# A change to a kernel

A Trainium2 kernel in raw Bass. Each change is traced through the code before it is run; then its result is given, and at the end why.

## The inputs

From the reference program:

~~~python
kernel_name = 'mk_decoder_postln_d2_seqx_r4_54d250'
~~~

The reference program's inputs, by name, type and shape:

~~~text
x: float32 [4, 1024, 256]
ctx_768: float32 [4, 77, 192]
L0_attn_w_attn: float32 [256, 768]
L0_attn_b_attn: float32 [768]
L0_attn_la_attn: float32 [256, 16]
L0_attn_lb_attn: float32 [16, 768]
L0_attn_w_proj: float32 [256, 256]
L0_attn_b_proj: float32 [256]
L0_attn_la_proj: float32 [256, 16]
L0_attn_lb_proj: float32 [16, 256]
L0_attn_kv_scale: float32 []
L0_attn_kv_zero_point: float32 []
L0_xattn_Wq: float32 [256, 256]
L0_xattn_bq: float32 [256]
L0_xattn_Wk: float32 [192, 256]
L0_xattn_bk: float32 [256]
L0_xattn_Wv: float32 [192, 256]
L0_xattn_bv: float32 [256]
L0_xattn_Wo: float32 [256, 256]
L0_xattn_bo: float32 [256]
L0_ffn_w1: float32 [1024, 256]
L0_ffn_conv_w: float32 [1024, 1, 3]
L0_ffn_conv_b: float32 [1024]
L0_ffn_w2: float32 [256, 1024]
L1_attn_A: float32 [64]
L1_attn_B_w: float32 [64, 256]
L1_attn_B_b: float32 [64]
L1_attn_C_w: float32 [256, 64]
L1_attn_C_b: float32 [256]
L1_attn_D_w: float32 [256, 256]
L1_attn_D_b: float32 [256]
L1_xattn_Wq: float32 [256, 1024]
L1_xattn_Wk: float32 [192, 1024]
L1_xattn_Wv: float32 [192, 1024]
L1_xattn_Wo: float32 [1024, 256]
L1_xattn_bo: float32 [256]
L1_ffn_ln1_g: float32 [256]
L1_ffn_ln1_b: float32 [256]
L1_ffn_w1: float32 [1024, 256]
L1_ffn_b1: float32 [1024]
L1_ffn_ln2_g: float32 [1024]
L1_ffn_ln2_b: float32 [1024]
L1_ffn_w2: float32 [256, 1024]
L1_ffn_b2: float32 [256]
~~~

## The kernel

This version passes the check below. Parts that the changes do not touch are left out, as marked.

~~~python
from contextlib import ExitStack
import numpy as np
import concourse.bass as bass
from concourse import mybir
from concourse.alu_op_type import AluOpType as ALU
F32 = mybir.dt.float32
BF16 = mybir.dt.bfloat16
ACT = mybir.ActivationFunctionType
AX = mybir.AxisListType
B, S, D = 4, 1024, 256
P = 128
NT = B * S // P
NC = S // P
KD = D // P
H0, DH0 = 16, 16
NCTX, DC = 77, 192
HID = 1024
KH = HID // P
STATE = 64
RANK = 16
LORA_SCALE = 2.0
SC = H0 * NCTX
VR, VN = 112, SC // 112
BANK = 512
MAGIC = 1.5 * 2.0 ** 23
# ... lines 26 to 28 left out
def landed(i, n):
    return 16 * (i // n + 1)
class Stage:
    def __init__(self, nc, name):
        self.nc, self.name, self.held = nc, name, []
    def sems(self, names):
        got = [self.nc.alloc_semaphore(f"{self.name}_{n}") for n in names.split()]
        self.held += got
        return got
    def slots(self, name, n):
        return self.sems(" ".join(f"{name}{u}" for u in range(n)))
# ... lines 40 to 43 left out
def decoder(nc, A, out):
    V, G, C, T, SP = nc.vector, nc.gpsimd, nc.scalar, nc.tensor, nc.sync
    top = ExitStack()
    def sb(ctx, name, shape, dt=F32):
        return ctx.enter_context(nc.sbuf_tensor(name, shape, dt))
    def ring(ctx, name, n, shape, dt=F32):
        return [sb(ctx, f"{name}{u}", shape, dt) for u in range(n)]
    PS = top.enter_context(nc.psum_tensor("PS", [P, 8 * BANK], F32))
    def bank(i, n=1):
        return PS[:, i * BANK:(i + n) * BANK]
    X = sb(top, "X", [P, NT, D])
# ... lines 55 to 58 left out
    x_rows = A["x"].rearrange("b s d -> (b s) d")
# ... lines 60 to 63 left out
    def row(name):
        return A[name].partition_broadcast(P)
    def transposes(src, dst, n):
        idm = identb if src.dtype == BF16 else ident
        for i in range(n):
            last = T.transpose(dst[:, i * P:(i + 1) * P], src[:, i * P:(i + 1) * P], idm[:, :])
        return last
    class Norm:
        def __init__(self, st, ctx, name, width, n=4):
            self.n, self.k, self.w = n, -(-width // BANK), min(BANK, width)
            self.six = ring(ctx, f"{name}_six", n, [P, 2, 6])
            self.mv, self.ve = ring(ctx, f"{name}_mv", n, [P, 2]), ring(ctx, f"{name}_ve", n, [P, 1])
            self.rs = ring(ctx, f"{name}_rs", n, [P, 1])
            self.stats_done, self.aggr_done, self.ve_done, self.rstd_done = st.sems(
                f"{name}_stats {name}_aggr {name}_ve {name}_rstd")
        def dve_stats(self, i, src):
            six = self.six[i % self.n]
            for h in range(self.k):
                V.bn_stats(six[:, h, :], src[:, h * self.w:(h + 1) * self.w]).then_inc(self.stats_done, 1)
        def dve_moments(self, i):
            u = i % self.n
            V.wait_ge(self.stats_done, self.k * (i + 1))
            V.bn_aggr(self.mv[u][:, :], self.six[u][:, 0:self.k, :].rearrange("p a b -> p (a b)")).then_inc(self.aggr_done, 1)
            V.wait_ge(self.aggr_done, i + 1)
            V.tensor_scalar(self.ve[u][:, :], self.mv[u][:, 1:2], EPS, None, ALU.add).then_inc(self.ve_done, 1)
        def pool_rstd(self, i):
            u = i % self.n
            G.wait_ge(self.ve_done, i + 1)
            G.tensor_tensor(self.rs[u][:, :], self.ve[u][:, :], neghalf[:, :], ALU.pow).then_inc(self.rstd_done, 1)
        def dve_apply(self, i, dst, src):
            u = i % self.n
# ... lines 95 to 102 stand in the diff
        def dve_max(self, i, src):
            V.tensor_reduce(self.amax[i % self.n][:, :], src, AX.X, ALU.max, apply_absolute_value=True).then_inc(self.max_done, 1)
        def dve_clip(self, i):
# ... lines 106 to 111 stand in the diff
            V.reciprocal(self.qs[u][:, :], self.amax[u][:, :]).then_inc(self.inv_done, 1)
        def dve_factor(self, i):
            u = i % self.n
# ... lines 115 to 121 stand in the diff
            return V.tensor_scalar(dst, tmp, MAGIC, None, ALU.subtract)
    st = Stage(nc, "init")
    i_zero, i_ident = st.sems("zero ident")
    def pool_init():
        G.memset(ident[:, :], 0.0).then_inc(i_zero, 1)
        G.wait_ge(i_zero, 1)
        G.affine_select(out=ident[:, :], in_=ident[:, :], compare_op=ALU.not_equal, fill=1.0,
                        base=0, pattern=[[-1, P]], channel_multiplier=1).then_inc(i_ident, 1)
    def dve_init():
        V.memset(ones[:, :], 1.0)
        V.memset(neghalf[:, :], -0.5)
# ... lines 133 to 150 left out
    def project_qkv():
        ctx, st = ExitStack(), Stage(nc, "qkv")
        w, bias = sb(ctx, "wqkv", [P, KD, 3 * D]), sb(ctx, "bqkv", [P, 3 * D])
        la, laT, lb = ring(ctx, "la", 2, [P, KD, RANK]), ring(ctx, "laT", 2, [RANK, D]), ring(ctx, "lb", 2, [RANK, 3 * D])
        xs, xT, kvf = ring(ctx, "xs", 4, [P, D]), ring(ctx, "xT", 4, [P, D]), ring(ctx, "kvf", 4, [P, 2 * D])
        kv_in, lora_in0, lora_in1, bias_in, kv_step, la_turned, la_ready, lora_made, w_ready = st.sems(
# ... lines 157 to 159 left out
        tr, xT_done, mm, y_done, clip_done, round_done, bias_ready = st.sems("tr xT mm y clip round bias_ready")
# ... lines 161 to 163 left out
        def sp():
            SP.dma_start(kvs[:, 0:1], A["L0_attn_kv_scale"].partition_broadcast(P)).then_inc(kv_in, 16)
            SP.dma_start(zp[:, :], A["L0_attn_kv_zero_point"].partition_broadcast(P)).then_inc(kv_in, 16)
            for f, (w_, w_name, la_name, lb_name, n, _) in enumerate(folds):
                SP.dma_start(la[f][:, :, :], A["L0_attn_" + la_name].rearrange("(k p) n -> p k n", p=P)).then_inc(lora_in[f], 16)
                SP.dma_start(lb[f][:, 0:n], A["L0_attn_" + lb_name]).then_inc(lora_in[f], 16)
                SP.dma_start(w_[:, :, :], A["L0_attn_" + w_name].rearrange("(k p) n -> p k n", p=P)).then_inc(lora_in[f], 16)
            SP.dma_start(bias[:, :], row("L0_attn_b_attn")).then_inc(bias_in, 16)
            SP.dma_start(bp[:, :], row("L0_attn_b_proj")).then_inc(bias_in, 16)
            for i in range(NT):
                if i >= 4:
                    SP.wait_ge(tr, i - 3)
                SP.dma_start(xs[i % 4][:, :], x_rows[tokens(i), :]).then_inc(x_in[i % 4], 16)
        def pe():
# ... lines 178 to 182 left out
            for f, (_, _, _, _, n, b0) in enumerate(folds):
                T.wait_ge(la_ready, f + 1)
                for j, (k, c, m) in enumerate(pieces(n)):
                    T.matmul(bank(b0 + j)[:, 0:m], laT[f][:, k * P:(k + 1) * P], lb[f][:, c:c + m],
                             start=True, stop=True).then_inc(lora_made, 1)
            T.wait_ge(w_ready, 6)
            for j in range(NT + 1):
                if j >= 1:
# ... lines 191 to 199 left out
                    last.then_inc(mm, 1)
                if j < NT:
                    T.wait_ge(x_in[j % 4], landed(j, 4))
                    if j >= 4:
                        T.wait_ge(xT_done, j - 3)
                    transposes(xs[j % 4], bank(j % 4), KD).then_inc(tr, 1)
        def act():
# ... lines 207 to 209 left out
            for i in range(NT):
                C.wait_ge(tr, i + 1)
                if i >= 4:
                    C.wait_ge(mm, i - 3)
                C.copy(xT[i % 4][:, :], bank(i % 4)[:, 0:D]).then_inc(xT_done, 1)
        def dve():
# ... lines 216 to 219 left out
            V.tensor_scalar(kvs[:, 2:3], kvs[:, 2:3], MAGIC, MAGIC, ALU.add, ALU.subtract).then_inc(kv_step, 1)
# ... lines 221 to 226 left out
            V.tensor_scalar(bias[:, 0:D], bias[:, 0:D], kvs[:, 0:1], None, ALU.mult).then_inc(bias_ready, 1)
            V.tensor_scalar(bias[:, D:], bias[:, D:], kvs[:, 1:2], zp[:, :], ALU.mult, ALU.add).then_inc(bias_ready, 1)
# ... lines 229 to 235 left out
            for j in range(NT + 2):
                if j >= 2:
                    i = j - 2
                    f = kvf[i % 4]
                    V.wait_ge(clip_done, i + 1)
                    V.tensor_scalar(f[:, :], f[:, :], MAGIC, MAGIC, ALU.add, ALU.subtract).then_inc(round_done, 1)
# ... lines 242 to 244 left out
                if 1 <= j <= NT:
# ... lines 246 to 248 left out
                    V.wait_ge(mm, i + 1)
                    V.scalar_tensor_tensor(pair_view(Q, i), acc[:, 0:D].rearrange("p (h d) -> p h d", d=32), kvs[:, 0:1],
                                           bias[:, 0:D].rearrange("p (h d) -> p h d", d=32), ALU.mult, ALU.add)
                    V.scalar_tensor_tensor(f[:, :], acc[:, D:3 * D], kvs[:, 1:2], bias[:, D:], ALU.mult, ALU.add).then_inc(y_done, 1)
                    V.wait_ge(y_done, i + 1)
                    V.tensor_scalar(f[:, :], f[:, :], 0.0, 255.0, ALU.max, ALU.min).then_inc(clip_done, 1)
# ... lines 255 to 260 left out
    def self_attention():
        ctx, st = ExitStack(), Stage(nc, "attn")
# ... lines 263 to 274 left out
        m_zero, m_made, ready = st.sems("m_zero m_made ready")
        KE_done, vone_done, split, KT_tr, KT_done, QT1_tr, QT1_done, s_done, m_done, neg, QT2_tr, QT2_done = st.sems(
            "KE vone split KT_tr KT QT1_tr QT1 s m neg QT2_tr QT2")
        t_done, e_done, pv_done, OT_done, O_tr, fin = st.sems("t e pv OT O_tr fin")
# ... lines 279 to 285 left out
        def pe():
            def scores(i, j):
                e, at = j // NB, 0
                buf, rows = bank(j % 2), slice(64 * e, 64 * e + 48)
# ... lines 290 to 305 left out
            def by_key(i, j):
                e, at = j % 2, 0
                buf, rows = bank(3 + j % 3), slice(64 * e, 64 * e + 51)
# ... lines 309 to 503 left out
    class Cross:
        def __init__(self, layer):
            self.L = f"L{layer}_xattn_"
            self.narrow = layer == 0
            self.dh = 16 if self.narrow else 64
            self.nblk, self.hb = H0 * self.dh // P, P // self.dh
            self.wdt, self.inner = self.hb * NCTX, H0 * self.dh
            self.meets = [(i, j) for i in range(VN) for j in range(self.nblk)
                          if j * self.wdt < (i + 1) * VR and (j + 1) * self.wdt > i * VR]
            self.ctx = ph = ExitStack()
            L, nblk = self.L, self.nblk
            self.bo, self.hm, self.bcol = sb(ph, L + "bo", [P, D]), sb(ph, L + "hm", [P, self.hb]), sb(ph, L + "bcol", [P, 3, nblk])
            if self.narrow:
                self.KX = sb(ph, L + "KX", [P, nblk, B, self.wdt])
                self.VB = sb(ph, L + "VB", [VR, len(self.meets), B, P])
                self.wq = sb(ph, L + "wq", [P, KD, self.inner])
                self.wo = sb(ph, L + "wo", [P, nblk, D])
            else:
                self.M = sb(ph, L + "M", [P, KD, B, SC])
                self.VW = sb(ph, L + "VW", [VR, VN, B, D])
# ... lines 524 to 542 left out
            ctx_s, wk = sb(pre, L + "ctx", [NCTX, B, DC]), sb(pre, L + "wk", [P, 2, inner])
# ... lines 544 to 727 left out
    def cross_layer0(XQ, RS):
        x = Cross(0)
        x.prepare()
        ctx, st = x.ctx, Stage(nc, "cross0")
        wdt, nblk, bo, bcol = x.wdt, x.nblk, x.bo, x.bcol
        cx, oT = ring(ctx, "cx", 2, [P, D]), ring(ctx, "c_oT", 2, [P, D])
        xT, qT, aT = ring(ctx, "d_xT", 2, [P, D]), ring(ctx, "d_qT", 2, [P, D]), ring(ctx, "d_aT", 2, [P, D])
        xb, s = ring(ctx, "d_xb", 4, [P, D]), ring(ctx, "d_s", 4, [P, SC])
# ... lines 736 to 750 left out
        def on(i):
            return 0 <= i < NT
# ... lines 753 to 757 left out
        def pe():
            tb = bank(3)[:, D:2 * D].bitcast(BF16)
            for j in range(LAST + 1):
# ... lines 761 to 792 left out
                if on(f):
# ... lines 794 to 798 left out
                    transposes(X[:, f, :], bank(3), KD).then_inc(d_tr, 1)
# ... lines 800 to 830 left out
        def dve():
            V.memset(XQ[:, :, :, 0:W:W - 1], 0.0)
            V.memset(RS[:, :, 0:W:W - 1], 0.0)
            for j in range(LAST + 1):
                p, sc, c, q, o = j - 5, j - 4, j - 1, j - 8, j - 6
                if on(p):
                    V.wait_ge(d_exp, p + 1)
                    V.tensor_reduce(den[p % 4][:, :], by_head(s[p % 4][:, :]), AX.X, ALU.add).then_inc(d_den, 1)
# ... lines 839 to 849 left out
                if on(sc):
                    V.wait_ge(d_clip, sc + 1)
                    V.tensor_reduce(mx[sc % 4][:, :], by_head(s[sc % 4][:, :]), AX.X, ALU.max).then_inc(d_mx, 1)
                    V.wait_ge(d_mx, sc + 1)
                    V.tensor_sub(by_head(s[sc % 4][:, :]), by_head(s[sc % 4][:, :]), over_keys(mx[sc % 4])).then_inc(d_sub, 1)
                if on(c):
                    V.wait_ge(c_y, c + 1)
                    nC.dve_stats(c, cx[c % 2])
                    nC.dve_moments(c)
                if on(q):
                    V.wait_ge(d_xn, q + 1)
                    qE.dve_max(q, X[:, q, :])
                    qE.dve_clip(q)
                if on(c):
                    nC.dve_apply(c, X[:, c, :], cx[c % 2][:, :]).then_inc(c_xn, 1)
                if on(q):
                    qE.dve_inverse(q)
                    qE.dve_factor(q)
                    qE.dve_scale(q, et[q % 2][:, :], X[:, q, :])
# ... lines 869 to 871 left out
                    qE.dve_round(q, eq[q % 2][:, :], et[q % 2][:, :]).then_inc(e_xq, 1)
                    V.tensor_copy(dsc[q % 2][:, :], qE.amax[q % 4][:, :].broadcast_to([P, P])).then_inc(e_ds, 1)
                if on(o):
                    V.wait_ge(d_mm, o + 1)
                    V.wait_ge(d_xb, o + 1)
                    V.tensor_add(xb[o % 4][:, :], bank(7)[:, 0:D], xb[o % 4][:, :]).then_inc(d_y, 1)
                    V.wait_ge(d_y, o + 1)
                    nD.dve_stats(o, xb[o % 4])
                    nD.dve_moments(o)
                    nD.dve_apply(o, X[:, o, :], xb[o % 4][:, :]).then_inc(d_xn, 1)
        def act():
            tb = bank(3)[:, D:2 * D].bitcast(BF16)
            for j in range(LAST + 1):
                e, c, sc, f, o, p = j - 9, j - 1, j - 4, j - 3, j - 6, j - 5
                if on(e):
                    at = (e // B) * P + 1
                    C.wait_ge(e_bc, e + 1)
                    C.copy(XQ[:, :, e % B, at:at + P], tb[:, 0:D].rearrange("p (k n) -> p k n", k=KD)).then_inc(e_xqT, 1)
                    C.copy(RS[:, e % B, at:at + P], bank(3)[:, 0:P]).then_inc(e_rsb, 1)
                if on(c):
                    C.wait_ge(c_tr, c + 1)
                    C.copy(oT[c % 2][:, :], bank(7)[:, 0:D]).then_inc(c_oT, 1)
                if on(f):
                    C.wait_ge(d_tr, f + 1)
                    C.copy(xT[f % 2][:, :], bank(3)[:, 0:D]).then_inc(d_xT, 1)
                if on(o):
                    C.wait_ge(d_o, o + 1)
                    C.copy(aT[o % 2][:, :], bank(7)[:, 0:D]).then_inc(d_aT, 1)
                if on(f):
# ... lines 901 to 903 left out
                    for q in range(nblk):
                        last = C.activation(qT[f % 2][:, q * P:(q + 1) * P], bank(3)[:, q * P:(q + 1) * P], ACT.Identity,
                                            bias=bcol[:, 0, q:q + 1], scale=1.0)
# ... lines 907 to 910 left out
                if on(p):
# ... lines 912 to 914 left out
                    C.copy(pT[p % 2][:, :], PS[0:VR, 4 * BANK:4 * BANK + VN * P]).then_inc(d_pT, 1)
        def pool():
            for j in range(LAST + 1):
                p, c, a, f, o = j - 5, j - 1, j, j - 3, j - 6
                if on(p):
                    G.wait_ge(d_rden, p + 1)
                    G.tensor_tensor(by_head(s[p % 4][:, :]), by_head(s[p % 4][:, :]), over_keys(den[p % 4]), ALU.mult).then_inc(d_p, 1)
                if on(a):
                    G.wait_ge(x_in[a % 2], landed(a, 2))
                    G.tensor_tensor(cx[a % 2][:, :], cx[a % 2][:, :], bp[:, :], ALU.add).then_inc(c_xb, 1)
                if on(c):
                    nC.pool_rstd(c)
                if on(f):
                    G.wait_ge(c_xn, f + 1)
                    if f >= 4:
                        G.wait_ge(d_xn, f - 3)
                    G.tensor_tensor(xb[f % 4][:, :], X[:, f, :], bo[:, :], ALU.add).then_inc(d_xb, 1)
                if on(o):
                    nD.pool_rstd(o)
        sp()
        pe()
        dve()
        act()
        pool()
# ... lines 939 to 945 stand in the diff
        def prepare(self):
            name, rows, cols, wT, scale = self.name, self.rows, self.cols, self.wT, self.scale
            kr, kc = rows // P, cols // P
            pre, st = ExitStack(), Stage(nc, name)
            w, wb = sb(pre, name + "_w", [P, kr, cols]), sb(pre, name + "_wb", [P, kr, cols], BF16)
            part, inv = sb(pre, name + "_part", [P, 1]), sb(pre, name + "_inv", [P, 1])
            w_in, summed, total, step, rounded, turned, copied = st.sems("w_in summed total step rounded turned copied")
            def sp():
                SP.dma_start(w[:, :, :], self.dram.rearrange("(k p) n -> p k n", p=P)).then_inc(w_in, 16)
            def dve():
                V.wait_ge(w_in, 16)
                V.tensor_reduce(part[:, :], w[:, :, :], AX.XY, ALU.add, apply_absolute_value=True).then_inc(summed, 1)
                V.wait_ge(total, 1)
                V.tensor_scalar(scale[:, :], bank(0)[:, 0:1], 1.0 / (rows * cols), 1e-5, ALU.mult, ALU.max).then_inc(step, 1)
                V.wait_ge(step, 1)
                V.reciprocal(inv[:, :], scale[:, :]).then_inc(step, 1)
                V.wait_ge(step, 2)
                V.tensor_scalar(w[:, :, :], w[:, :, :], inv[:, :], 1.0, ALU.mult, ALU.min).then_inc(step, 1)
                V.wait_ge(step, 3)
                V.tensor_scalar(w[:, :, :], w[:, :, :], -1.0, MAGIC, ALU.max, ALU.add).then_inc(step, 1)
                V.wait_ge(step, 4)
                V.tensor_scalar(wb[:, :, :], w[:, :, :], MAGIC, None, ALU.subtract).then_inc(rounded, 1)
# ... lines 968 to 974 stand in the diff
                T.wait_ge(rounded, 1)
                for c in range(kc):
                    tb = bank(c % 8).bitcast(BF16)
                    for r in range(kr):
                        last = T.transpose(tb[:, r * P:(r + 1) * P], wb[:, r, c * P:(c + 1) * P], identb[:, :])
                    last.then_inc(turned, 1)
            sp()
            dve()
            pe()
            st.end()
            pre.close()
    class Recurrence:
        def __init__(self, ctx):
            self.ST, self.BU = sb(ctx, "ST", [P, 2, S]), sb(ctx, "BU", [P, 2, S])
            self.aexp, self.bb = sb(ctx, "aexp", [P, 1]), sb(ctx, "bb", [P, 1])
            self.BwT, self.CwT = sb(ctx, "BwT", [P, KD, STATE]), sb(ctx, "CwT", [P, D])
            self.DwT, self.cd = sb(ctx, "DwT", [P, KD, D]), sb(ctx, "cd", [P, D])
            self.zero = sb(ctx, "zero", [P, 1])
        def prepare(self):
# ... lines 994 to 996 left out
            in_, turned = st.sems("in turned")
            def sp():
                for h in range(2):
                    rows = slice(64 * h, 64 * h + 64)
                    SP.dma_start(self.aexp[rows, :], A["L1_attn_A"].rearrange("(n a) -> n a", a=1)).then_inc(in_, 16)
                    SP.dma_start(self.bb[rows, :], A["L1_attn_B_b"].rearrange("(n a) -> n a", a=1)).then_inc(in_, 16)
                    SP.dma_start(cwt[:, :, h, :], A["L1_attn_C_w"].rearrange("(k p) n -> p k n", p=P)).then_inc(in_, 16)
                SP.dma_start(bw[:, :], A["L1_attn_B_w"]).then_inc(in_, 16)
                SP.dma_start(dw[:, :, :], A["L1_attn_D_w"].rearrange("(k p) n -> p k n", p=P)).then_inc(in_, 16)
# ... lines 1006 to 1020 left out
                V.wait_ge(in_, 160)
                V.tensor_add(self.cd[:, :], self.cd[:, :], db[:, :])
                for k in range(KD):
                    V.wait_ge(turned, k + 1)
                    V.tensor_copy(self.BwT[:, k, :], bank(k)[:, 0:STATE])
                    V.tensor_copy(self.CwT[:, k * P:(k + 1) * P], bank(k)[:, P:2 * P])
                    V.tensor_copy(self.DwT[:, k, :], bank(k)[:, 2 * P:4 * P])
            sp()
            pe()
            act()
            dve()
            st.end()
# ... lines 1033 to 1039 stand in the diff
        cw, cb, sc2 = sb(ctx, "f_cw", [P, KH, 3]), sb(ctx, "f_cb", [P, KH]), sb(ctx, "f_sc2", [P, 1])
        HW = P + 2
        h, c0, g = ring(ctx, "f_h", 2, [P, KH, HW]), ring(ctx, "f_c0", 2, [P, KH, P]), ring(ctx, "f_g", 2, [P, KH, P])
        tmp, hq, hqT = ring(ctx, "f_tmp", 2, [P, HID]), ring(ctx, "f_hq", 2, [P, HID], BF16), ring(ctx, "f_hqT", 2, [P, HID], BF16)
        y, xT, ds = ring(ctx, "f_y", 2, [P, D]), ring(ctx, "f_xT", 2, [P, D]), ring(ctx, "f_ds", 4, [P, 1])
        conv_in, conv_ready, f_mm, f_h, f_cm, f_cC, f_cL, f_cR, f_tanh, f_silu = st.sems(
            "conv_in conv_ready mm h cm cC cL cR tanh silu")
        f_gtr, f_hq, f_ds, f_hqtr, f_hqT, f_mm2, f_y, f_xn, f_xtr, f_xT, f_bmm, f_bu, step = st.sems(
            "gtr hq ds hqtr hqT mm2 y xn xtr xT bmm bu step")
        qF, nF = Quant(st, ctx, "qF", least=2e-5), Norm(st, ctx, "nF", D)
        def on(i):
            return 0 <= i < NT
        def sp():
            with nc.allow_non_contiguous_dma("convolution weights"):
                SP.dma_start(cw[:, :, :], A["L0_ffn_conv_w"].rearrange("(j p) a k -> p j (a k)", p=P)).then_inc(conv_in, 16)
                SP.dma_start(cb[:, :], A["L0_ffn_conv_b"].rearrange("(j p) -> p j", p=P)).then_inc(conv_in, 16)
        def rows(i):
            return slice(64 * (i % 2), 64 * (i % 2) + 64)
        def pe():
            for j in range(NT + 3):
                a, c, d = j, j - 2, j - 3
                if on(d):
# ... lines 1062 to 1064 left out
                    transposes(hq[d % 2], bank(6).bitcast(BF16), KH).then_inc(f_hqtr, 1)
                if on(c):
                    T.wait_ge(f_silu, c + 1)
                    if c >= 1:
                        T.wait_ge(qF.scaled_done, c)
                    transposes(g[c % 2][:, :, :].rearrange("p k n -> p (k n)"), bank(4, 2), KH).then_inc(f_gtr, 1)
                if on(d):
# ... lines 1072 to 1074 left out
                    for k in range(KH):
                        last = T.matmul(bank(7)[:, 0:D], hqT[d % 2][:, k * P:(k + 1) * P], w2.wT[:, k, :], start=k == 0, stop=k == KH - 1)
                    last.then_inc(f_mm2, 1)
                if on(a):
# ... lines 1079 to 1082 left out
                    for q in range(KH):
                        at = (q // 3) * BANK + (q % 3) * HW
                        for k in range(KD):
                            last = T.matmul(PS[:, at:at + HW], w1.wT[:, k, q * P:(q + 1) * P],
                                            XQ[:, k, a % B, (a // B) * P:(a // B) * P + HW], start=k == 0, stop=k == KD - 1)
                    last.then_inc(f_mm, 1)
                if on(d):
# ... lines 1090 to 1092 left out
                    transposes(X[:, d, :], bank(3), KD).then_inc(f_xtr, 1)
                    T.wait_ge(f_xT, d + 1)
                    for k in range(KD):
                        last = T.matmul(bank(3)[rows(d), D:D + P], R.BwT[:, k, :], xT[d % 2][:, k * P:(k + 1) * P],
                                        start=k == 0, stop=k == KD - 1)
                    last.then_inc(f_bmm, 1)
        def dve():
            V.wait_ge(conv_in, 32)
            V.tensor_scalar(cw[:, :, :], cw[:, :, :], w1.scale[:, :], None, ALU.mult).then_inc(conv_ready, 1)
            V.tensor_scalar(sc2[:, :], w2.scale[:, :], 0.5, None, ALU.mult).then_inc(conv_ready, 1)
            V.wait_ge(conv_ready, 2)
            def tap(i, k, src, dst):
                for q in range(KH):
                    last = V.scalar_tensor_tensor(dst[i % 2][:, q, :], h[i % 2][:, q, k:k + P], cw[:, q, k:k + 1],
                                                  src[i % 2][:, q, :], ALU.mult, ALU.add)
                return last
            for j in range(NT + 3):
                a, b, c, d = j, j - 1, j - 2, j - 3
                if on(d):
# ... lines 1112 to 1114 left out
                    V.tensor_copy(hqT[d % 2][:, :], bank(6).bitcast(BF16)).then_inc(f_hqT, 1)
                if on(c):
                    V.wait_ge(f_gtr, c + 1)
                    qF.dve_max(c, bank(4, 2))
                if on(d):
                    V.wait_ge(f_mm2, d + 1)
                    V.scalar_tensor_tensor(y[d % 2][:, :], bank(7)[:, 0:D], ds[d % 4][:, :], X[:, d, :], ALU.mult, ALU.add).then_inc(f_y, 1)
# ... lines 1122 to 1126 left out
                if on(d):
                    V.wait_ge(f_y, d + 1)
                    nF.dve_stats(d, y[d % 2])
                if on(c):
                    qF.dve_clip(c)
                if on(d):
                    nF.dve_moments(d)
                if on(c):
                    qF.dve_inverse(c)
# ... lines 1136 to 1138 left out
                if on(d):
                    nF.dve_apply(d, X[:, d, :], y[d % 2][:, :]).then_inc(f_xn, 1)
                if on(c):
                    qF.dve_factor(c)
                    qF.dve_scale(c, tmp[c % 2][:, :], bank(4, 2))
# ... lines 1144 to 1146 left out
                if on(c):
                    if c >= 2:
                        V.wait_ge(f_hqtr, c - 1)
                    qF.dve_round(c, hq[c % 2][:, :], tmp[c % 2][:, :]).then_inc(f_hq, 1)
                if on(b):
                    V.wait_ge(f_tanh, b + 1)
                    gf = g[b % 2][:, :, :].rearrange("p j n -> p (j n)")
                    V.scalar_tensor_tensor(gf, c0[b % 2][:, :, :].rearrange("p j n -> p (j n)"), 1.0, gf, ALU.add, ALU.mult).then_inc(f_silu, 1)
                if on(d):
                    V.wait_ge(f_bmm, d + 1)
                    V.tensor_scalar(R.BU[rows(d), (d % B) // 2, (d // B) * P:(d // B) * P + P], bank(3)[rows(d), D:D + P],
                                    R.bb[rows(d), :], None, ALU.add).then_inc(f_bu, 1)
                if on(a):
                    V.wait_ge(f_mm, a + 1)
                    for q0, k in ((0, 3), (3, 3), (6, 2)):
                        rs = RS[:, a % B, (a // B) * P:(a // B) * P + HW]
                        last = V.tensor_mul(h[a % 2][:, q0:q0 + k, :], bank(q0 // 3)[:, 0:k * HW].rearrange("p (j n) -> p j n", j=k),
                                            rs.unsqueeze(1).broadcast_to([P, k, HW]))
                    last.then_inc(f_h, 1)
                if on(c):
                    V.tensor_scalar(ds[c % 4][:, :], qF.amax[c % 4][:, :], sc2[:, :], None, ALU.mult).then_inc(f_ds, 1)
        def act():
            WIN = S // NT
            def states(t0, t1):
                for t in range(t0, t1):
                    if t % P == 0:
                        C.wait_ge(f_bu, B * (t // P) + B)
                    for n in range(2):
                        if t:
                            C.wait_ge(step, 2 * t - 1 + n)
                        C.activation(R.ST[:, n, t:t + 1], R.ST[:, n, t - 1:t] if t else R.zero[:, :], ACT.Tanh,
                                     bias=R.BU[:, n, t:t + 1], scale=R.aexp[:, :]).then_inc(step, 1)
            for j in range(NT + 8):
# ... lines 1180 to 1182 left out
                if on(b):
                    C.wait_ge(f_cR, b + 1)
                    C.activation(c0[b % 2][:, :, :], g[b % 2][:, :, :], ACT.Tanh, scale=0.5).then_inc(f_tanh, 1)
                if on(w):
                    states(WIN * w + WIN // 2, WIN * w + WIN)
        def pool():
            for j in range(NT + 3):
                b, d = j - 1, j - 3
                if on(b):
# ... lines 1192 to 1196 left out
                    G.tensor_tensor(c0[b % 2][:, :, :], h[b % 2][:, :, 1:P + 1], cw[:, :, 1:2].broadcast_to([P, KH, P]), ALU.mult).then_inc(f_cm, 1)
# ... lines 1198 to 1208 left out
    def cross_layer1(R):
        x = Cross(1)
        x.prepare()
        ctx, st = x.ctx, Stage(nc, "cross1")
        bo = x.bo
        ib, iT = ring(ctx, "i_xb", 2, [P, D]), ring(ctx, "i_xT", 2, [P, D])
        xT, xb, s = ring(ctx, "l_xT", 2, [P, D]), ring(ctx, "l_xb", 4, [P, D]), ring(ctx, "l_s", 4, [P, SC])
        mx, den = ring(ctx, "l_mx", 4, [P, H0]), ring(ctx, "l_den", 4, [P, H0])
        pT = ring(ctx, "l_pT", 2, [VR, VN * P])
        i_tr, i_xT, i_mm, i_xb, i_y, i_xn = st.sems("i_tr i_xT i_mm i_xb i_y i_xn")
        d_tr, d_xT, d_xb, d_sc, d_mx, d_sub, d_exp, d_den, d_rden, d_p, d_ptr, d_pT, d_mm, d_y, d_xn = st.sems(
# ... lines 1220 to 1226 left out
        def on(i):
            return 0 <= i < NT
        def pe():
            for j in range(LAST + 1):
                c, sc, f, o, p = j - 1, j - 4, j - 3, j - 6, j - 5
                if on(c):
# ... lines 1233 to 1236 left out
                    transposes(X[:, c, :], bank(7), KD).then_inc(i_tr, 1)
# ... lines 1238 to 1247 left out
                if on(c):
                    T.wait_ge(i_xT, c + 1)
                    rows = slice(64 * (c % 2), 64 * (c % 2) + 64)
                    for k in range(KD):
                        T.matmul(bank(7)[:, 0:D], iT[c % 2][:, k * P:(k + 1) * P], R.DwT[:, k, :], start=k == 0, stop=False)
                    T.matmul(bank(7)[:, 0:D], R.ST[rows, (c % B) // 2, (c // B) * P:(c // B) * P + P], R.CwT[rows, :],
                             start=False, stop=True).then_inc(i_mm, 1)
                if on(f):
# ... lines 1256 to 1258 left out
                    transposes(X[:, f, :], bank(3), KD).then_inc(d_tr, 1)
# ... lines 1260 to 1276 left out
        def dve():
            for j in range(LAST + 1):
                p, sc, c, o = j - 5, j - 4, j - 1, j - 6
                if on(p):
                    V.wait_ge(d_exp, p + 1)
                    V.tensor_reduce(den[p % 4][:, :], by_head(s[p % 4][:, :]), AX.X, ALU.add).then_inc(d_den, 1)
# ... lines 1283 to 1288 left out
                if on(sc):
                    V.wait_ge(d_sc, sc + 1)
                    V.tensor_reduce(mx[sc % 4][:, :], by_head(PS[:, 0:SC]), AX.X, ALU.max).then_inc(d_mx, 1)
# ... lines 1292 to 1295 left out
                if on(c):
                    V.wait_ge(i_y, c + 1)
                    nI.dve_stats(c, ib[c % 2])
                    nI.dve_moments(c)
                    nI.dve_apply(c, X[:, c, :], ib[c % 2][:, :]).then_inc(i_xn, 1)
                if on(o):
                    V.wait_ge(d_mm, o + 1)
                    V.wait_ge(d_xb, o + 1)
                    V.tensor_add(xb[o % 4][:, :], bank(7)[:, 0:D], xb[o % 4][:, :]).then_inc(d_y, 1)
                    V.wait_ge(d_y, o + 1)
                    nD.dve_stats(o, xb[o % 4])
                    nD.dve_moments(o)
                    nD.dve_apply(o, X[:, o, :], xb[o % 4][:, :]).then_inc(d_xn, 1)
        def act():
            for j in range(LAST + 1):
                c, sc, f, p = j - 1, j - 4, j - 3, j - 5
                if on(c):
                    C.wait_ge(i_tr, c + 1)
                    C.copy(iT[c % 2][:, :], bank(7)[:, 0:D]).then_inc(i_xT, 1)
                if on(f):
# ... lines 1316 to 1318 left out
                    C.copy(xT[f % 2][:, :], bank(3)[:, 0:D]).then_inc(d_xT, 1)
# ... lines 1320 to 1322 left out
                if on(p):
# ... lines 1324 to 1326 left out
                    C.copy(pT[p % 2][:, :], PS[0:VR, 4 * BANK:4 * BANK + VN * P]).then_inc(d_pT, 1)
        def pool():
            for j in range(LAST + 1):
                p, c, a, f, o = j - 5, j - 1, j, j - 3, j - 6
                if on(p):
                    G.wait_ge(d_rden, p + 1)
                    G.tensor_tensor(by_head(s[p % 4][:, :]), by_head(s[p % 4][:, :]), over_keys(den[p % 4]), ALU.mult).then_inc(d_p, 1)
                if on(c):
                    nI.pool_rstd(c)
                if on(a):
                    if a >= 2:
                        G.wait_ge(i_xn, a - 1)
                    G.tensor_tensor(ib[a % 2][:, :], X[:, a, :], R.cd[:, :], ALU.add).then_inc(i_xb, 1)
                if on(f):
# ... lines 1341 to 1343 left out
                    G.tensor_tensor(xb[f % 4][:, :], X[:, f, :], bo[:, :], ALU.add).then_inc(d_xb, 1)
# ... lines 1345 to 1347 left out
        dve()
        act()
        pool()
        st.end()
        ctx.close()
    def ffn1():
        ctx = ExitStack()
        w1, w2 = Ternary(ctx, "j_w1T", A["L1_ffn_w1"], HID, D), Ternary(ctx, "j_w2T", A["L1_ffn_w2"], D, HID)
        w1.prepare()
        w2.prepare()
        st = Stage(nc, "ffn1")
# ... lines 1359 to 1376 stand in the diff
            for d, n in ((g1_, "ln1_g"), (b1_, "ln1_b"), (g2_, "ln2_g"), (b2_, "ln2_b"), (bh, "b1"), (bo, "b2")):
                SP.dma_start(d[:, :], row("L1_ffn_" + n)).then_inc(vec_in, 16)
            for i in range(NT):
                SP.wait_ge(n_xn, i + 1)
                SP.dma_start(out_rows[tokens(i), :], xn[i % 4][:, :]).then_inc(out_st[i % 4], 16)
# ... lines 1382 to 1394 stand in the diff
                    for c in range(2):
                        for k in range(KD):
                            last = T.matmul(bank(1 + 2 * (b % 2) + c), xqT[b % 2][:, k * P:(k + 1) * P],
# ... lines 1398 to 1407 stand in the diff
                    for k in range(KH):
# ... lines 1409 to 1505 stand in the diff
        pe()
        dve()
        act()
        pool()
        st.end()
        ctx.close()
    project_qkv()
    self_attention()
    qkv.close()
    R = Recurrence(mid)
    quant = ExitStack()
    XQ, RS = sb(quant, "XQ", [P, KD, B, W], BF16), sb(quant, "RS", [P, B, W])
# ... lines 1518 to 1525 left out
INPUTS = ["x", "ctx_768", "L0_attn_w_attn", "L0_attn_b_attn", "L0_attn_la_attn", "L0_attn_lb_attn", "L0_attn_w_proj",
          "L0_attn_b_proj", "L0_attn_la_proj", "L0_attn_lb_proj", "L0_attn_kv_scale", "L0_attn_kv_zero_point",
          "L0_xattn_Wq", "L0_xattn_bq", "L0_xattn_Wk", "L0_xattn_bk", "L0_xattn_Wv", "L0_xattn_bv", "L0_xattn_Wo",
          "L0_xattn_bo", "L0_ffn_w1", "L0_ffn_conv_w", "L0_ffn_conv_b", "L0_ffn_w2", "L1_attn_A", "L1_attn_B_w",
# ... lines 1530 to 1547 left out
~~~

## The check

Each version is built for the chip and then run in the instruction-level simulator with its race detector on. The run must end, and the outputs must be finite and agree with the reference within bounds. A version can fail by a data race, a semaphore race, a deadlock, NaN or inf, wrong values, a read of memory that it has not written, or a refusal by the build. The simulator fills memory that was never written with NaN and refuses most reads of bytes that still belong to an earlier tile. The race detector takes semaphore waits and drains, with what follows from them, as order. Queue order serves between TensorE's matmuls and transposes, except in the row-tile case below; on another engine it does not order a compute instruction's write after an earlier compute instruction's read, whatever the distance. It also counts as data races, when nothing orders them, two engines on one PSUM bank and 32-partition quadrant, reads included; two matmuls from different row tiles of one tiling mode into one bank and quadrant; and two Pool instructions in which different Q7 cores both read or both write the same 16 partitions, the cores being counted from each operand's start partition. A wait on an engine's compute instruction covers its earlier compute instructions. Most reads of SBUF or PSUM bytes last written under another tensor's name are refused, padding included.

## Change 1, to the kernel above

~~~diff
--- before.py
+++ after.py
@@ -95,8 +95,8 @@
             V.wait_ge(self.rstd_done, i + 1)
             return V.tensor_scalar(dst, src, self.mv[u][:, 0:1], self.rs[u][:, :], ALU.subtract, ALU.mult)
     class Quant:
-        def __init__(self, st, ctx, name, n=4, least=1e-5):
-            self.n, self.least = n, least
+        def __init__(self, st, ctx, name, n=4, least=1e-5, whole=False):
+            self.n, self.least, self.whole = n, least, whole
             self.amax, self.qs = ring(ctx, f"{name}_amax", n, [P, 1]), ring(ctx, f"{name}_qs", n, [P, 1])
             self.max_done, self.clip_done, self.inv_done, self.qs_done, self.scaled_done = st.sems(
                 f"{name}_max {name}_clip {name}_inv {name}_qs {name}_scaled")
@@ -106,6 +106,10 @@
             a = self.amax[i % self.n][:, :]
             V.wait_ge(self.max_done, i + 1)
             V.tensor_scalar(a, a, self.least, None, ALU.max).then_inc(self.clip_done, 1)
+        def dve_level(self, i):
+            a = self.amax[i % self.n][:, :]
+            V.wait_ge(self.max_done, i + 1)
+            V.tensor_scalar(a, a, self.least, 1.0 / 127.0, ALU.max, ALU.mult).then_inc(self.clip_done, 1)
         def dve_inverse(self, i):
             u = i % self.n
             V.wait_ge(self.clip_done, i + 1)
@@ -115,7 +119,7 @@
             V.wait_ge(self.inv_done, i + 1)
             V.tensor_scalar(self.qs[u][:, :], self.qs[u][:, :], 127.0, None, ALU.mult).then_inc(self.qs_done, 1)
         def dve_scale(self, i, tmp, src):
-            V.wait_ge(self.qs_done, i + 1)
+            V.wait_ge(self.inv_done if self.whole else self.qs_done, i + 1)
             V.tensor_scalar(tmp, src, self.qs[i % self.n][:, :], MAGIC, ALU.mult, ALU.add).then_inc(self.scaled_done, 1)
         def dve_round(self, i, dst, tmp):
             V.wait_ge(self.scaled_done, i + 1)
@@ -939,7 +943,8 @@
         st.end()
         ctx.close()
     class Ternary:
-        def __init__(self, ctx, name, dram, rows, cols):
+        def __init__(self, ctx, name, dram, rows, cols, steps=1.0):
+            self.steps = steps
             self.name, self.dram, self.rows, self.cols = name, dram, rows, cols
             self.wT = sb(ctx, name, [P, cols // P, rows], BF16)
             self.scale = sb(ctx, name + "_scale", [P, 1])
@@ -968,7 +973,7 @@
                 for c in range(kc):
                     V.wait_ge(turned, c + 1)
                     V.tensor_copy(wT[:, c, :], bank(c % 8).bitcast(BF16)[:, 0:rows]).then_inc(copied, 1)
-                V.tensor_scalar(scale[:, :], scale[:, :], 1.0 / 127.0, None, ALU.mult)
+                V.tensor_scalar(scale[:, :], scale[:, :], self.steps, None, ALU.mult)
             def pe():
                 T.wait_ge(summed, 1)
                 T.matmul(bank(0)[:, 0:1], ones[:, :], part[:, :], start=True, stop=True).then_inc(total, 1)
@@ -1033,7 +1038,7 @@
             pre.close()
     def ffn0_and_recurrence(R, XQ, RS):
         ctx = ExitStack()
-        w1, w2 = Ternary(ctx, "f_w1T", A["L0_ffn_w1"], HID, D), Ternary(ctx, "f_w2T", A["L0_ffn_w2"], D, HID)
+        w1, w2 = Ternary(ctx, "f_w1T", A["L0_ffn_w1"], HID, D, 1.0 / 127.0), Ternary(ctx, "f_w2T", A["L0_ffn_w2"], D, HID, 1.0 / 127.0)
         w1.prepare()
         w2.prepare()
         st = Stage(nc, "ffn0")
@@ -1359,18 +1364,20 @@
         g1_, b1_ = sb(ctx, "j_g1", [P, D]), sb(ctx, "j_b1", [P, D])
         g2_, b2_ = sb(ctx, "j_g2", [P, HID]), sb(ctx, "j_b2", [P, HID])
         bh, bo = sb(ctx, "j_bh", [P, HID]), sb(ctx, "j_bo", [P, D])
+        up, down = sb(ctx, "j_up", [P, 1]), sb(ctx, "j_down", [P, 1])
         xb, l1 = ring(ctx, "j_xb", 4, [P, D]), ring(ctx, "j_l1", 4, [P, D])
-        ds, ds2 = ring(ctx, "j_ds", 4, [P, 1]), ring(ctx, "j_ds2", 4, [P, 1])
-        tmp, xq, xqT = ring(ctx, "j_tmp", 2, [P, D]), ring(ctx, "j_xq", 2, [P, D], BF16), ring(ctx, "j_xqT", 2, [P, D], BF16)
-        h, tmp2 = ring(ctx, "j_h", 4, [P, HID]), ring(ctx, "j_tmp2", 2, [P, HID])
-        hq, hqT = ring(ctx, "j_hq", 2, [P, HID], BF16), ring(ctx, "j_hqT", 2, [P, HID], BF16)
+        ds, ds2, nb = ring(ctx, "j_ds", 4, [P, 1]), ring(ctx, "j_ds2", 4, [P, 1]), ring(ctx, "j_nb", 4, [P, 1])
+        t1, xqT = ring(ctx, "j_t1", 2, [P, D]), ring(ctx, "j_xqT", 2, [P, D], BF16)
+        h, hn = ring(ctx, "j_h", 3, [P, HID]), ring(ctx, "j_hn", 3, [P, HID])
+        t2, hqT = ring(ctx, "j_t2", 2, [P, HID]), ring(ctx, "j_hqT", 2, [P, HID], BF16)
         y, xn = ring(ctx, "j_y", 2, [P, D]), ring(ctx, "j_xn", 4, [P, D])
-        vec_in, j_ln, j_lg, j_lb, j_xb, j_xq, j_ds, j_tr, j_xqT, j_mm, j_h, j_gelu = st.sems(
-            "vec_in ln lg lb xb xq ds tr xqT mm h gelu")
-        j_l2, j_l2g, j_l2b, j_hq, j_ds2, j_hqtr, j_hqT, j_mm2, n_y, n_xn = st.sems("l2 l2g l2b hq ds2 hqtr hqT mm2 y xn")
+        vec_in, consts, j_ln, j_lg, j_lb, j_xb, j_ds, j_tr, j_xqT, j_mm, j_h, j_gelu = st.sems(
+            "vec_in consts ln lg lb xb ds tr xqT mm h gelu")
+        j_nb, j_norm, j_l2g, j_l2b, j_t2, j_ds2, j_hqtr, j_hqT, j_mm2, n_y, n_xn = st.sems(
+            "nb norm l2g l2b t2 ds2 hqtr hqT mm2 y xn")
         out_st = st.slots("out_st", 4)
         n1, n2, n3 = Norm(st, ctx, "n1", D), Norm(st, ctx, "n2", HID), Norm(st, ctx, "n3", D)
-        q1, q2 = Quant(st, ctx, "q1"), Quant(st, ctx, "q2")
+        q1, q2 = Quant(st, ctx, "q1", whole=True), Quant(st, ctx, "q2", whole=True)
         def on(i):
             return 0 <= i < NT
         def sp():
@@ -1382,13 +1389,19 @@
             for u in range(4):
                 SP.wait_ge(out_st[u], 16 * (NT // 4))
         def pe():
-            for j in range(NT + 4):
-                b, d = j - 1, j - 3
+            for j in range(NT + 5):
+                b, d = j - 1, j - 4
                 if on(b):
-                    T.wait_ge(j_xq, b + 1)
+                    T.wait_ge(q1.scaled_done, b + 1)
                     if b >= 1:
                         T.wait_ge(j_xqT, b)
-                    transposes(xq[b % 2], bank(0).bitcast(BF16), KD).then_inc(j_tr, 1)
+                    transposes(t1[b % 2], bank(0), KD).then_inc(j_tr, 1)
+                if on(d):
+                    T.wait_ge(j_t2, d + 1)
+                    if d >= 1:
+                        T.wait_ge(j_hqT, d)
+                    transposes(t2[d % 2], bank(5, 2), KH).then_inc(j_hqtr, 1)
+                if on(b):
                     T.wait_ge(j_xqT, b + 1)
                     if b >= 2:
                         T.wait_ge(j_h, b - 1)
@@ -1398,10 +1411,6 @@
                                             w1.wT[:, k, c * BANK:(c + 1) * BANK], start=k == 0, stop=k == KD - 1)
                     last.then_inc(j_mm, 1)
                 if on(d):
-                    T.wait_ge(j_hq, d + 1)
-                    if d >= 2:
-                        T.wait_ge(j_hqT, d - 1)
-                    transposes(hq[d % 2], bank(5 + d % 2).bitcast(BF16), KH).then_inc(j_hqtr, 1)
                     T.wait_ge(j_hqT, d + 1)
                     if d >= 1:
                         T.wait_ge(n_y, d)
@@ -1409,97 +1418,114 @@
                         last = T.matmul(bank(7)[:, 0:D], hqT[d % 2][:, k * P:(k + 1) * P], w2.wT[:, k, :], start=k == 0, stop=k == KH - 1)
                     last.then_inc(j_mm2, 1)
         def dve():
+            V.memset(up[:, :], MAGIC)
+            V.memset(down[:, :], -MAGIC).then_inc(consts, 1)
             V.wait_ge(vec_in, 96)
-            for j in range(NT + 5):
-                a, b, c, d, e = j, j - 1, j - 2, j - 3, j - 4
-                if on(c):
-                    V.wait_ge(j_gelu, c + 1)
-                    n2.dve_stats(c, h[c % 4])
-                    n2.dve_moments(c)
+            for j in range(NT + 6):
+                a, b, c, d, e = j, j - 1, j - 2, j - 4, j - 5
+                if on(b):
+                    V.wait_ge(j_lb, b + 1)
+                    q1.dve_max(b, l1[b % 4][:, :])
                 if on(e):
                     V.wait_ge(j_mm2, e + 1)
                     V.wait_ge(j_xb, e + 1)
                     V.wait_ge(j_ds2, e + 1)
                     V.scalar_tensor_tensor(y[e % 2][:, :], bank(7)[:, 0:D], ds2[e % 4][:, :], xb[e % 4][:, :], ALU.mult, ALU.add).then_inc(n_y, 1)
+                if on(b):
+                    q1.dve_level(b)
+                if on(e):
                     V.wait_ge(n_y, e + 1)
                     n3.dve_stats(e, y[e % 2])
+                if on(b):
+                    q1.dve_inverse(b)
+                if on(e):
                     n3.dve_moments(e)
                 if on(b):
-                    V.wait_ge(j_lb, b + 1)
-                    q1.dve_max(b, l1[b % 4][:, :])
-                    q1.dve_clip(b)
-                    q1.dve_inverse(b)
-                    q1.dve_factor(b)
-                    q1.dve_scale(b, tmp[b % 2][:, :], l1[b % 4][:, :])
                     if b >= 2:
                         V.wait_ge(j_tr, b - 1)
-                    q1.dve_round(b, xq[b % 2][:, :], tmp[b % 2][:, :]).then_inc(j_xq, 1)
+                    q1.dve_scale(b, t1[b % 2][:, :], l1[b % 4][:, :])
                     V.tensor_scalar(ds[b % 4][:, :], q1.amax[b % 4][:, :], w1.scale[:, :], None, ALU.mult).then_inc(j_ds, 1)
-                if on(e):
-                    if e >= 4:
-                        V.wait_ge(out_st[e % 4], landed(e - 4, 4))
-                    n3.dve_apply(e, xn[e % 4][:, :], y[e % 2][:, :]).then_inc(n_xn, 1)
-                if on(c):
-                    n2.dve_apply(c, h[c % 4][:, :], h[c % 4][:, :]).then_inc(j_l2, 1)
                 if on(d):
                     V.wait_ge(j_l2b, d + 1)
-                    q2.dve_max(d, h[d % 4][:, :])
-                    q2.dve_clip(d)
+                    q2.dve_max(d, hn[d % 3][:, :])
+                    q2.dve_level(d)
                     q2.dve_inverse(d)
-                    q2.dve_factor(d)
-                    q2.dve_scale(d, tmp2[d % 2][:, :], h[d % 4][:, :])
-                    if d >= 2:
-                        V.wait_ge(j_hqtr, d - 1)
-                    q2.dve_round(d, hq[d % 2][:, :], tmp2[d % 2][:, :]).then_inc(j_hq, 1)
                     V.tensor_scalar(ds2[d % 4][:, :], q2.amax[d % 4][:, :], w2.scale[:, :], None, ALU.mult).then_inc(j_ds2, 1)
+                if on(c):
+                    V.wait_ge(j_gelu, c + 1)
+                    n2.dve_stats(c, h[c % 3])
+                    n2.dve_moments(c)
                 if on(a):
                     n1.dve_stats(a, X[:, a, :])
                     n1.dve_moments(a)
                 if on(b):
                     V.wait_ge(j_mm, b + 1)
                     V.wait_ge(j_ds, b + 1)
-                    V.scalar_tensor_tensor(h[b % 4][:, :], bank(1 + 2 * (b % 2), 2), ds[b % 4][:, :], bh[:, :], ALU.mult, ALU.add).then_inc(j_h, 1)
+                    if b >= 3:
+                        V.wait_ge(j_norm, b - 2)
+                    V.scalar_tensor_tensor(h[b % 3][:, :], bank(1 + 2 * (b % 2), 2), ds[b % 4][:, :], bh[:, :], ALU.mult, ALU.add).then_inc(j_h, 1)
+                if on(e):
+                    if e >= 4:
+                        V.wait_ge(out_st[e % 4], landed(e - 4, 4))
+                    n3.dve_apply(e, xn[e % 4][:, :], y[e % 2][:, :]).then_inc(n_xn, 1)
                 if on(a):
                     if a >= 4:
                         V.wait_ge(q1.scaled_done, a - 3)
                     n1.dve_apply(a, l1[a % 4][:, :], X[:, a, :]).then_inc(j_ln, 1)
         def act():
-            for j in range(NT + 4):
-                b, d = j - 1, j - 3
+            C.wait_ge(consts, 1)
+            for j in range(NT + 5):
+                b, c, d = j - 1, j - 2, j - 4
+                if on(d):
+                    C.wait_ge(q2.inv_done, d + 1)
+                    if d >= 2:
+                        C.wait_ge(j_hqtr, d - 1)
+                    C.activation(t2[d % 2][:, :], hn[d % 3][:, :], ACT.Identity, bias=up[:, :], scale=q2.qs[d % 4][:, :]).then_inc(j_t2, 1)
                 if on(b):
                     C.wait_ge(j_tr, b + 1)
                     if b >= 2:
                         C.wait_ge(j_mm, b - 1)
-                    C.copy(xqT[b % 2][:, :], bank(0).bitcast(BF16)[:, 0:D]).then_inc(j_xqT, 1)
+                    C.activation(xqT[b % 2][:, :], bank(0)[:, 0:D], ACT.Identity, bias=down[:, :], scale=1.0).then_inc(j_xqT, 1)
+                if on(c):
+                    C.wait_ge(j_nb, c + 1)
+                    if c >= 3:
+                        C.wait_ge(j_t2, c - 2)
+                    C.activation(hn[c % 3][:, :], h[c % 3][:, :], ACT.Identity, bias=nb[c % 4][:, :], scale=n2.rs[c % 4][:, :]).then_inc(j_norm, 1)
                 if on(d):
                     C.wait_ge(j_hqtr, d + 1)
                     if d >= 2:
                         C.wait_ge(j_mm2, d - 1)
-                    C.copy(hqT[d % 2][:, :], bank(5 + d % 2).bitcast(BF16)).then_inc(j_hqT, 1)
+                    C.activation(hqT[d % 2][:, :], bank(5, 2), ACT.Identity, bias=down[:, :], scale=1.0).then_inc(j_hqT, 1)
                 if on(b):
                     C.wait_ge(j_h, b + 1)
-                    C.activation(h[b % 4][:, :], h[b % 4][:, :], ACT.Gelu).then_inc(j_gelu, 1)
+                    C.activation(h[b % 3][:, :], h[b % 3][:, :], ACT.Gelu).then_inc(j_gelu, 1)
         def pool():
             G.wait_ge(vec_in, 96)
-            for j in range(NT + 5):
-                a, b, c, e = j, j - 1, j - 2, j - 4
+            for j in range(NT + 6):
+                a, c, e = j, j - 2, j - 5
                 if on(c):
                     n2.pool_rstd(c)
-                if on(b):
-                    if b >= 4:
-                        G.wait_ge(n_y, b - 3)
-                    G.tensor_tensor(xb[b % 4][:, :], X[:, b, :], bo[:, :], ALU.add).then_inc(j_xb, 1)
+                    G.wait_ge(n2.rstd_done, c + 1)
+                    if c >= 4:
+                        G.wait_ge(j_norm, c - 3)
+                    G.tensor_scalar(nb[c % 4][:, :], n2.mv[c % 4][:, 0:1], n2.rs[c % 4][:, :], -1.0, ALU.mult, ALU.mult).then_inc(j_nb, 1)
                 if on(e):
                     n3.pool_rstd(e)
-                if on(c):
-                    G.wait_ge(j_l2, c + 1)
-                    G.tensor_tensor(h[c % 4][:, :], h[c % 4][:, :], g2_[:, :], ALU.mult).then_inc(j_l2g, 1)
-                    G.wait_ge(j_l2g, c + 1)
-                    G.tensor_tensor(h[c % 4][:, :], h[c % 4][:, :], b2_[:, :], ALU.add).then_inc(j_l2b, 1)
                 if on(a):
                     n1.pool_rstd(a)
+                    if a >= 4:
+                        G.wait_ge(n_y, a - 3)
+                    G.tensor_tensor(xb[a % 4][:, :], X[:, a, :], bo[:, :], ALU.add).then_inc(j_xb, 1)
+                if on(c):
+                    G.wait_ge(j_norm, c + 1)
+                    G.tensor_tensor(hn[c % 3][:, :], hn[c % 3][:, :], g2_[:, :], ALU.mult).then_inc(j_l2g, 1)
+                if on(a):
                     G.wait_ge(j_ln, a + 1)
                     G.tensor_tensor(l1[a % 4][:, :], l1[a % 4][:, :], g1_[:, :], ALU.mult).then_inc(j_lg, 1)
+                if on(c):
+                    G.wait_ge(j_l2g, c + 1)
+                    G.tensor_tensor(hn[c % 3][:, :], hn[c % 3][:, :], b2_[:, :], ALU.add).then_inc(j_l2b, 1)
+                if on(a):
                     G.wait_ge(j_lg, a + 1)
                     G.tensor_tensor(l1[a % 4][:, :], l1[a % 4][:, :], b1_[:, :], ALU.add).then_inc(j_lb, 1)
         sp()
~~~

### Trace

1. The hunks in order.
   - `Quant` gains `whole`, default False, and a new `dve_level` that works in place on `amax` and increments `clip_done`.
   - `dve_scale` waits on `inv_done` instead of `qs_done` when `whole` is set.
   - `Ternary` gains `steps`, default 1.0, which replaces the fixed `1.0 / 127.0` on `scale`. `ffn0` passes `1.0 / 127.0`.
   - `ffn1` buffers: `up`, `down` and `nb` are new. `t1` and `t2` (F32) replace `tmp`, `xq`, `tmp2` and `hq`. `h` goes from 4 slots to 3, and `hn` has 3 slots. Semaphores `consts`, `j_nb`, `j_norm` and `j_t2` are new.
   - PE: F32 transposes go into bank 0 and banks 5-6. `d` moves from `j - 3` to `j - 4`, and the range becomes `NT + 5`.
   - DVE: two memsets are added, `d = j - 4`, `e = j - 5`, and the blocks are reordered.
   - ACT: the shift, the unshift and the normalisation of `hn` become `Identity` activations.
   - Pool: `nb` is added, and `xb` moves from index `b` to index `a`. `e = j - 5`, and the multiply and add blocks are interleaved.

2. Is the scale still right? `dve_level` leaves max(amax, least)/127 in `amax`, and `dve_inverse` makes `qs` its reciprocal, 127/amax. `ds` is `amax` times `w1.scale`, with `w1.scale` now left without its 1/127. The 1/127 occurs once in `ffn1`. In `ffn0` the `Ternary` calls pass it explicitly, and `qE` and `qF` keep `whole=False`, so nothing changes there.

3. Are the new constants present before use? `up` and `down` are written by DVE memsets, and `consts` is incremented by the second. ACT begins with `C.wait_ge(consts, 1)`. The check says that a wait on an engine's compute instruction covers its earlier compute instructions, and both memsets are compute, so `up` is covered too.

4. Are the new operands legal and exact? `t1` is F32, so `transposes` picks `ident`, and the destination `bank(0)` is F32. Each output is 128 columns wide. For KH = 8, four fit in bank 5 and four in bank 6. Neither bank is shared with the h products (banks 1 to 4) or with bank 7. Adding `-MAGIC` to MAGIC plus an integer leaves that integer, at most 127 in size, which bf16 holds. `nb` is made on Pool from SBUF operands only, so the Trainium skill's rule that GpSimd cannot reach PSUM is kept. The SBUF total cannot be formed because other allocations are left out. The printed growth is about 3 KiB per partition.

5. Are the PSUM rings ordered? Bank 0 is rewritten after `T.wait_ge(j_xqT, b)`. Banks 5-6 are rewritten after `T.wait_ge(j_hqT, d)`. Banks 1-4 wait on `j_h` at `b - 1`, and bank 7 waits on `n_y` at `d`. Each wait names the reader of the previous contents.

6. Do the three-slot rings hold? `h[b % 3]` at b = 3 reuses slot 0 after `V.wait_ge(j_norm, 1)`, so normalisation 0 has read it. `hn[c % 3]` at c = 3 waits `C.wait_ge(j_t2, 1)`, so the shift of tile 0 has read it; that shift itself followed `inv_done`, hence the DVE maximum. `n2.rs[c % 4]` at c = 4 is rewritten by Pool, which at c = 3 already waited `j_norm` ≥ 4, so normalisation 0 is done. These close.

7. Does the four-slot `xb` ring survive the longer pipeline? Pool writes `xb[a % 4]` at trip j = a:
   `if a >= 4: G.wait_ge(n_y, a - 3)`.
   DVE reads `xb[e % 4]` at trip j = e + 5, in the instruction that increments `n_y`. From `xb` write to its read there are now five trips. The wait at a = 4 asks for `n_y` ≥ 1, which is y of tile 0, and DVE reaches e = 0 only at j = 5. The question is whether DVE can get that far while Pool stands at j = 4.

8. First trips by hand. At j = 0, Pool computes rstd 0, writes `xb[0]`, and makes `l1[0]` with `j_lb` = 1. Through j = 3 the guard `a >= 4` is false, so `j_lb` reaches 4 after `a = 3`. The other blocks up to there have their producers: for example, DVE at j = 3 needs `j_gelu` 2 from ACT at j = 2, and `j_mm` 3 from PE at j = 3.

9. Pool at j = 4: c = 2 and a = 4, with e = -1 off. It issues `n2.pool_rstd(2)`, then `nb[2]`, then `n1.pool_rstd(4)`. It then meets `G.wait_ge(n_y, 1)`. Everything after it in the Pool program stays behind, in this trip the `xb` add for a = 4, the g2 and b2 work for c = 2, and the l1 multiply and add for a = 4. In particular the fifth increment of `j_lb` comes from the add at a = 4, which is after this wait.

10. DVE at j = 4: e = -1, so `n_y` gets no increment. It needs `j_lb` ≥ 4 (present), `j_l2b` ≥ 1 for d = 0 (Pool made it at j = 2), `j_gelu` ≥ 3, `j_mm` ≥ 4, and rstd 4 from n1, which Pool issued before its wait. So DVE finishes j = 4 and goes on.

11. DVE at j = 5: b = 4, e = 0. The first block is
    `if on(b): V.wait_ge(j_lb, b + 1)`, that is, `j_lb` ≥ 5.
    Only after it stands the block for e, whose `scalar_tensor_tensor` does `.then_inc(n_y, 1)`. `j_lb` is 4 and its fifth increment is held on Pool behind `n_y` ≥ 1. `n_y` is 0, and its first increment is held on DVE behind `j_lb` ≥ 5. Each queue is in order, so neither moves.

12. Could anything else raise either semaphore? `n_y` is incremented only in that DVE line, and `j_lb` only in the Pool add to `l1`; no other printed line increments them. Both belong to this stage's `st.sems`. Before the change `xb` was written at `b = j - 1` with `e = j - 4`. The same wait for tile 4 then stood on Pool at j = 5, and y of tile 0 was at j = 4, so it was met. Moving `xb` one trip earlier and `e` one trip later removed that room.

13. The remaining places, briefly. PE's `j_t2` wait before the `b` products is fed by ACT's first block, which needs `q2.inv_done` from the DVE `d` block, standing before DVE's wait on `j_mm`. That order does not close a cycle. `q1.qs` reuse is covered by the `q1.scaled_done` wait at `n1.dve_apply`. `ds` and `ds2` reuse is covered by `j_gelu` and `n_y`.

14. Weighing. The cycle between Pool's `G.wait_ge(n_y, 1)` at a = 4 and DVE's `V.wait_ge(j_lb, 5)` at j = 5 is met on every schedule, in the last stage of the kernel, with 32 tiles and so certainly more than four. No race, unwritten read or illegal operand was found ahead of it. A refusal over space cannot be excluded, since the total is unseen, but the growth is small. The forecast is a deadlock in `ffn1`.

Verdict before the run: it deadlocks (chance of passing: 2 in 100).

### Result

The version deadlocked.

~~~text
DeadlockException: Deadlock detected!
simulate(): machine quiescent with 19 timeline(s) still parked — deadlock:
  core 0 I-28197: parked on SemWait { wait: SyncWait { sync_type: semaphore, id: 122, ant_name: Some("ffn1_xn"), wait_mode: sem_ge_imm, wait_value: Some(1), wait_reg: None }, receive_overhead_ns: 0 }
  core 0 I-28320: parked on SemWait { wait: SyncWait { sync_type: semaphore, id: 143, ant_name: Some("ffn1_q1_scaled"), wait_mode: sem_ge_imm, wait_value: Some(5), wait_reg: None }, receive_overhead_ns: 12 }
  core 0 I-29338: parked on SemWait { wait: SyncWait { sync_type: semaphore, id: 104, ant_name: Some("ffn1_lb"), wait_mode: sem_ge_imm, wait_value: Some(5), wait_reg: None }, receive_overhead_ns: 7 }
  core 0 I-30807: parked on SemWait { wait: SyncWait { sync_type: semaphore, id: 146, ant_name: Some("ffn1_q2_inv"), wait_mode: sem_ge_imm, wait_value: Some(2), wait_reg: None }, receive_overhead_ns: 8 }
  core 0 I-31269: parked on SemWait { wait: SyncWait { sync_type: semaphore, id: 121, ant_name: Some("ffn1_y"), wait_mode: sem_ge_imm, wait_value: Some(1), wait_reg: None }, receive_overhead_ns: 35 }
[cut]
~~~

## Trying a fix

Steps 9 to 11 found it: Pool is the queue parked on `ffn1_y` 1, at a = 4, and DVE the one on `ffn1_lb` 5, at j = 5. The cut list shows five of 19. The repair must write `xb` one trip later.

~~~diff
--- before.py
+++ after.py
@@ -1503,5 +1503,5 @@
             G.wait_ge(vec_in, 96)
             for j in range(NT + 6):
-                a, c, e = j, j - 2, j - 5
+                a, b, c, e = j, j - 1, j - 2, j - 5
                 if on(c):
                     n2.pool_rstd(c)
@@ -1514,7 +1514,8 @@
                 if on(a):
                     n1.pool_rstd(a)
-                    if a >= 4:
-                        G.wait_ge(n_y, a - 3)
-                    G.tensor_tensor(xb[a % 4][:, :], X[:, a, :], bo[:, :], ALU.add).then_inc(j_xb, 1)
+                if on(b):
+                    if b >= 4:
+                        G.wait_ge(n_y, b - 3)
+                    G.tensor_tensor(xb[b % 4][:, :], X[:, b, :], bo[:, :], ALU.add).then_inc(j_xb, 1)
                 if on(c):
                     G.wait_ge(j_norm, c + 1)
~~~

At trip j Pool now waits for y of tile j - 5, which DVE makes at its own trip j after `j_lb` ≥ j, and Pool raised that at trip j - 1. PE's products for that y belong to trip j - 1. All 32 tiles of `xb` are still written, four slots suffice and no space is added. The remaining risk is a race or wrong value in later trips that the deadlock hid; the other rings' waits, recounted, hold. Chance of passing: 88 in 100.

The patched version passed the check.

The run confirms that the cycle is gone and that nothing behind it fails; the patched version was not run on a chip. The patch cures the fault with no added wait. It gives up one part of the change, the `xb` write at index `a`. "The repair must write `xb` one trip later" is too strong: by count, a fifth `xb` slot with reader, writer and guard matched would also open the cycle, though no run tested it.

## Why change 1 failed

The rule comes from the code and the Trainium skill's page on PSUM, which calls the GpSimd and VectorE queues strict FIFO: a wait whose increment stands behind another wait, which in turn needs an increment queued behind the first, never ends.

Before the change DVE made y of tile 0 at j = 4, one trip ahead of Pool's wait for it at j = 5, and the trip's `j_lb` wait stood after y.

A chip would hang as well, by the code and the FIFO rule; not run there.

The trace in hindsight. Steps 7 to 11 decided it, and step 12 closed the search for another source of either increment. Step 12's comparison with the earlier kernel holds, and the patched version restores half of it: the write is back at `b = j - 1`, while `e = j - 5` stays.

The growth of about 3 KiB in step 4 recounts, over the rings that changed, to 34 KiB against 31, plus a few bytes for `up`, `down` and `nb`. Step 4's space doubt rested on left-out allocations; the first run already settles it, since the kernel was built and simulated. The trace named no second fault, and the patched version showed none.

To carry over. When a software pipeline's read moves to a later trip or its write to an earlier one, recount the ring, by trip and by place within the trip: the slot-reuse wait must not hold back, on that in-order queue, an increment that the releasing engine needs before it reaches the release.
